# A change to a kernel

A Trainium2 kernel in raw Bass. Each change is traced through the code before it is run; then its result is given, and at the end why.

## The inputs

The reference program's inputs, by name, type and shape:

~~~text
L0_attn_x: float32 [4, 2048, 512]
L0_attn_ocr_context: float32 [4, 1024, 512]
L0_attn_Wq: float32 [512, 512]
L0_attn_bq: float32 [512]
L0_attn_Wk: float32 [512, 512]
L0_attn_bk: float32 [512]
L0_attn_Wv: float32 [512, 512]
L0_attn_bv: float32 [512]
L0_attn_Wo: float32 [512, 512]
L0_attn_bo: float32 [512]
L0_attn_ocr_bias: float32 [512]
L0_ffn_weight: float32 [512, 512]
L0_ffn_bias: float32 [512]
~~~

## The kernel

This version passes the check below. Parts that the changes do not touch are left out, as marked.

~~~python
import itertools
import math
from contextlib import ExitStack
import concourse.bass as bass
from concourse import mybir
F32 = mybir.dt.float32
F32R = mybir.dt.float32r
FP8 = mybir.dt.float8e4
ALU = mybir.AluOpType
ACT = mybir.ActivationFunctionType
AX = mybir.AxisListType
P = 128
D = 512
KB = D // P
B, S = 4, 2048
CH = 512
TT = CH // P
NCH = B * S // CH
QC = S // CH
HD = 32
HG = 4
NHG = D // (HG * HD)
NG = NHG * B
KT = S // P
SCALE = 1.0 / math.sqrt(HD)
BAND_R, BAND_V = 2, 0.1
EPS = 1e-5
FP6_MAX, QBLK, Q_EPS = 7.5, 32, 1e-30
NB = D // QBLK
NDEN = QC * HG * CH // P
GRID = 64.0
def keys_of(part_d, g):
    return part_d[QC * g:QC * (g + 1)].rearrange("u h t -> (u h t)").rearrange("(p n) -> p n", p=P)
def at_least(eng, sem, value):
    if isinstance(value, int) and value <= 0:
        return
    eng.wait_ge(sem, value)
def f32(ap):
    return ap.bitcast(F32)
def build(nc, x, wq, wk, wv, wo, bq, bk, bv, bo, ocr_bias, ffn_w, ffn_b, out):
    x_ch = x.rearrange("(c t p) d -> c p t d", t=TT, p=P)
    out_ch = out.rearrange("(c t p) d -> c p t d", t=TT, p=P)
    def dram(name, shape):
        return nc.dram_tensor(name, shape, F32, kind="Internal").ap()
    q_hi_d, q_lo_d = dram("q_hi_d", (NHG * NCH, P, CH)), dram("q_lo_d", (NHG * NCH, P, CH))
    k_hi_d, k_lo_d = dram("k_hi_d", (NHG * NCH, P, CH)), dram("k_lo_d", (NHG * NCH, P, CH))
    v_d = dram("v_d", (NHG * NCH, TT, P, P))
    xb_d = dram("xb_d", (NCH, P, TT, D))
    wo_hi_d, wo_lo_d = dram("wo_hi_d", (P, KB, D)), dram("wo_lo_d", (P, KB, D))
    wd_hi_d, wd_lo_d = dram("wd_hi_d", (P, KB, D)), dram("wd_lo_d", (P, KB, D))
    o_d = dram("o_d", (NHG * NCH, P, CH))
    sum_d = dram("sum_d", (NHG * NCH, HG, CH))
    rec_d = dram("rec_d", (NHG * NCH, HG, CH))
    ctx = ExitStack()
    with ctx:
        def sem(name):
            return ctx.enter_context(nc.semaphore(name))
        ident = ctx.enter_context(nc.sbuf_tensor("ident", [P, P], F32))
# ... lines 59 to 66 stand in the diff
    v.wait_ge(done, count)
    nc.vector.tensor_tensor(mom[:, 0, :], stats[:, :, 1], stats[:, :, 4], ALU.add).then_inc(done, 1)
    nc.vector.tensor_tensor(mom[:, 1, :], stats[:, :, 1], stats[:, :, 4], ALU.subtract).then_inc(done, 1)
    nc.vector.tensor_tensor(mom[:, 2, :], stats[:, :, 2], stats[:, :, 5], ALU.add).then_inc(done, 1)
    v.wait_ge(done, count + 3)
    nc.vector.tensor_scalar(mom[:, 0, :], mom[:, 0, :], 0.5, None, ALU.mult).then_inc(done, 1)
    nc.vector.tensor_tensor(mom[:, 1, :], mom[:, 1, :], mom[:, 1, :], ALU.mult).then_inc(done, 1)
    v.wait_ge(done, count + 5)
    nc.vector.scalar_tensor_tensor(out=mom[:, 3, :], in0=mom[:, 1, :], scalar=D / 4.0, in1=mom[:, 2, :],
                                   op0=ALU.mult, op1=ALU.add).then_inc(done, 1)
LN_STEPS = TT + 6
def project(nc, sem, ident, band_f, x_ch, wq, wk, wv, wo, bq, bk, bv, bo, ocr_bias, ffn_w,
# ... lines 79 to 92 left out
    RING = 4
    ctx = ExitStack()
    with ctx:
        def sb(name, shape, dt=F32):
            return ctx.enter_context(nc.sbuf_tensor(name, shape, dt))
        w_raw = sb("w_raw", [P, 3, KB, D])
        w_hi, w_lo = sb("w_hi", [P, 3, KB, D], F32R), sb("w_lo", [P, 3, KB, D], F32R)
        bias = sb("bias", [P, 3, NHG])
        bv_row = sb("bv_row", [P, D])
        xin, xhat = sb("xin", [P, TT, D]), sb("xhat", [P, TT, D])
        stats, mom = sb("stats", [P, TT, 6]), sb("mom", [P, 4, TT])
        std, rstd, eps = sb("std", [P, TT]), sb("rstd", [P, TT]), sb("eps", [P, 1])
# ... lines 105 to 107 left out
        bo_row, xb = sb("bo_row", [P, D]), sb("xb", [P, TT, D])
        wo_hi, wo_lo = sb("wo_hi", [P, KB, D], F32R), sb("wo_lo", [P, KB, D], F32R)
        wd_hi, wd_lo = sb("wd_hi", [P, KB, D], F32R), sb("wd_lo", [P, KB, D], F32R)
        fw_q, fw_d = sb("fw_q", [P, TT, D], FP8), sb("fw_d", [P, TT, D])
        peak, qs, qr = sb("w_peak", [P, TT, NB]), sb("w_qs", [P, TT, NB]), sb("w_qr", [P, TT, NB])
        fw, wo_raw = w_raw[:, 0], w_raw[:, 1]
        ps_t = ctx.enter_context(nc.psum_tensor("ps_t", [P, KB, CH], F32))
        ps_p = ctx.enter_context(nc.psum_tensor("ps_p", [P, RING, CH], F32))
        block = ctx.enter_context(nc.Block())
# ... lines 117 to 204 left out
            def normalise(c):
                v.wait_ge(std_ready, c + 1)
                nc.vector.reciprocal(rstd[:], std[:]).then_inc(rstd_ready, 1)
                at_least(v, turned, KB * c)
                v.wait_ge(rstd_ready, c + 1)
                for t in range(TT):
                    nc.vector.tensor_scalar(xhat[:, t, :], xin[:, t, :], mom[:, 0, t:t + 1], rstd[:, t:t + 1],
                                            ALU.subtract, ALU.mult).then_inc(xhat_ready, 1)
# ... lines 213 to 310 left out
        def _(pe):
            def turn(c):
                pe.wait_ge(xhat_ready, TT * c + TT)
                if not isinstance(c, int):
                    pe.wait_ge(wd_lo_done, KB)
                for k in range(KB):
                    for t in range(TT):
                        last = nc.tensor.transpose(ps_t[:, k, t * P:(t + 1) * P], xhat[:, t, k * P:(k + 1) * P], ident[:])
                    last.then_inc(turned, 1)
# ... lines 320 to 325 left out
            def products(c, n):
# ... lines 327 to 329 left out
                for k in range(KB):
# ... lines 331 to 336 left out
                    else:
                        toks = slice(n % TT * P, n % TT * P + P)
                        terms = ((x_hi[:, k, toks], w_hi[:, 2, k, :]), (x_hi[:, k, toks], w_lo[:, 2, k, :]),
                                 (x_lo[:, k, toks], w_hi[:, 2, k, :]))
                    for j, (lhs, rhs) in enumerate(terms):
                        last = nc.tensor.matmul(ps_p[:, n % RING], lhs, rhs, start=(k == 0 and j == 0),
# ... lines 343 to 348 left out
                    turn_weights()
                products(0, n)
            with pe.Fori(1, NCH) as c:
# ... lines 352 to 358 stand in the diff
    LEAD = 4
    ROWS = 3 * HD
    RING_S, RING_M = 3, 4
    MAXES = HG * TT * QC
# ... lines 363 to 372 stand in the diff
    v_loaded = [sem(f"v_loaded{i}") for i in range(QC)]
    ones_set, max_scored, max_taken, max_row, shift_loaded = (
        sem("ones_set"), sem("max_scored"), sem("max_taken"), sem("max_row"), sem("shift_loaded"))
    scored, p_ready, banded, paired = sem("scored"), sem("p_ready"), sem("banded"), sem("paired")
    merged = [sem(f"merged{i}") for i in range(CHAINS)]
    pv_done, sum_done, o_copied, sum_copied, o_out, sum_out = (
# ... lines 379 to 384 stand in the diff
        a, b = max(first, 0), min(last, CH)
        return (a, b, a - first) if a < b else None
    bands_to = list(itertools.accumulate(int(near(s) is not None) for s in range(ST)))
    def max_no(unit, j):
        return MAXES * unit + j + (unit - 1 + (j >= TURN_AFTER) if unit else 0)
    def turn_no(unit):
        return MAXES * (unit + 1) + unit + (TURN_AFTER if unit < NU - 1 else 0)
# ... lines 392 to 395 left out
    def turn_place(unit):
        return turn_no(unit) + (sums_before(unit + 1, TURN_AFTER) if unit < NU - 1 else NU - 2)
    def sum_place(unit):
        return max_place(unit + 2, SUM_AFTER) - 1 if unit < NU - 2 else MAXES * NU + NU + unit
    sum_places = {sum_place(unit): unit for unit in range(NU)}
    sums_to = list(itertools.accumulate(int(place in sum_places) for place in range(sum_place(NU - 1) + 1)))
# ... lines 402 to 407 stand in the diff
    with ctx:
        def sb(name, shape, dt=F32):
            return ctx.enter_context(nc.sbuf_tensor(name, shape, dt))
        q_st = sb("q_st", [P, QC, HG, CH], F32R)
        k_st = sb("k_st", [P, 2, QC, HG, CH], F32R)
        v_sb = sb("v_sb", [P, KT, P])
        p_sb = sb("p_sb", [P, SLOTS, HG, CH])
        pair = sb("pair", [P, PAIR_RING, HG, CH])
        ones = sb("ones", [P, HD])
        o_st, sum_st = sb("o_st", [P, CH]), sb("sum_st", [P, CH])
        den, rec = sb("den", [P, NDEN]), sb("rec", [P, NDEN])
# ... lines 419 to 427 stand in the diff
            def load_q(g, u):
                for r, part in enumerate((q_hi_d, q_hi_d, q_lo_d)):
                    sp.dma_start(f32(q_st[r * HD:(r + 1) * HD, u]),
                                 part[QC * g + u].rearrange("(h d) t -> d h t", d=HD)).then_inc(q_loaded[u], 16)
# ... lines 432 to 442 left out
            def store_o(unit):
                sp.wait_ge(o_copied, unit + 1)
                sp.dma_start(o_d[unit], o_st[:]).then_inc(o_out, 16)
            def store_sum(unit):
                sp.wait_ge(sum_copied, unit + 1)
                sp.dma_start(sum_d[unit], sum_st[::HD, :]).then_inc(sum_out, 16)
            def load_den(g):
                sp.wait_ge(sum_out, 16 * QC * (g + 1))
                sp.dma_start(den[:], keys_of(sum_d, g)).then_inc(den_loaded, 16)
# ... lines 452 to 457 stand in the diff
            for u in range(QC):
                load_v(0, u)
            put_shift(0)
            for unit in range(NU + 1):
                g, u = unit // QC, unit % QC
# ... lines 463 to 469 stand in the diff
                    if 0 < unit < NU and u == 0:
                        if kt == 10:
                            load_den(g - 1)
                        if kt == KT - 1:
# ... lines 474 to 481 left out
                    if g + 1 < NG:
# ... lines 483 to 488 left out
                        if u == QC - 1 and kt in (7, 11, 15):
                            n = (kt - 7) // 4
                            sp.wait_ge(pv_done, KT * unit + TT * (n + 1))
                            load_v(g + 1, n)
                    if 0 < g and u == 0 and kt == 1:
                        sp.wait_ge(scored, HG * (s - 1))
# ... lines 495 to 504 stand in the diff
                old = place - RING_M
                if old in sum_places:
                    pe.wait_ge(sum_copied, sum_places[old] + 1)
                else:
                    at_least(pe, max_taken, old + 1 - sums_to[max(old, 0)])
                return place % RING_M
# ... lines 511 to 520 left out
            def turn(unit):
                bank = free_bank(turn_place(unit))
                pe.wait_ge(max_row, unit + 1)
                nc.tensor.transpose(ps_m[0:HG * TT, bank, 0:P], neg_max[:], ident[:]).then_inc(max_scored, 1)
# ... lines 525 to 537 left out
            def weigh(s):
                unit, kt = s // KT, s % KT
                if kt == 0:
                    at_least(pe, o_copied, unit)
                if unit % QC == 0 and kt % TT == 0:
                    pe.wait_ge(v_loaded[kt // TT], 16 * (unit // QC + 1))
                pe.wait_ge(p_ready, HG * (s + 1))
# ... lines 545 to 559 stand in the diff
            def burst(s):
                if 3 <= s < ST + 3:
                    weigh(s - 3)
# ... lines 563 to 590 stand in the diff
                    act.wait_ge(pv_done, s - SLOTS + 1)
                    act.wait_ge(paired, (s - SLOTS) // 2 + 1)
                for h in range(HG):
                    if h == HG // 2 and unit > 0:
                        if kt == 1:
                            copy_o(unit - 1)
                        if kt == SUM_AT:
                            copy_sum(unit - 1)
# ... lines 599 to 606 stand in the diff
                n, col = j // (HG * TT), j % (HG * TT)
                v.wait_ge(max_scored, max_no(unit, j) + 1)
                nc.vector.tensor_reduce(part_max[:, unit % 2, col, n:n + 1], ps_m[:, max_place(unit, j) % RING_M, :],
                                        AX.X, ALU.max).then_inc(max_taken, 1)
            def rows(unit):
                v.wait_ge(max_taken, max_no(unit, MAXES - 1) + 1)
                nc.vector.tensor_reduce(neg_max[:], part_max[:, unit % 2], AX.X, ALU.max, negate=True).then_inc(max_row, 1)
            def turn(unit):
                v.wait_ge(max_scored, turn_no(unit) + 1)
                at_least(v, shift_loaded, 16 * unit)
                nc.vector.tensor_copy(shift[:], ps_m[0:HG * TT, turn_place(unit) % RING_M, 0:P]).then_inc(max_taken, 1)
# ... lines 618 to 624 left out
            def spread_band(s):
# ... lines 626 to 629 left out
                view = p_sb[:, s % SLOTS, :, q0:q1]
                factor = band_f[:, f0:f0 + q1 - q0].unsqueeze(1).to_broadcast([P, HG, q1 - q0])
                nc.vector.tensor_tensor(view, view, factor, ALU.mult).then_inc(banded, 1)
            def invert(g):
# ... lines 634 to 639 stand in the diff
            for j in range(HG * LEAD):
                ahead(1, j)
            for m in range(NM):
                for s in (2 * m, 2 * m + 1):
                    for h in range(HG):
                        ahead(*max_at(s, h))
# ... lines 646 to 657 stand in the diff
                s = 2 * m
                pool.wait_ge(p_ready, HG * (s + 2))
                if near(s) or near(s + 1):
# ... lines 661 to 666 left out
                nc.gpsimd.tensor_tensor(pair[:, m % PAIR_RING], p_sb[:, s % SLOTS], p_sb[:, (s + 1) % SLOTS],
                                        ALU.add).then_inc(paired, 1)
                if n >= CHAINS:
                    at_least(pool, merged[n % CHAINS], 16 * (merges_to(m) - 1))
# ... lines 671 to 926 stand in the diff
    import concourse.bacc as bacc
    from concourse.bass_utils import run_bass_kernel_spmd
    layout = {
        "x": np.ascontiguousarray(L0_attn_x).reshape(B * S, D),
# ... lines 931 to 945 left out
~~~

## The check

Each version is built for the chip and then run in the instruction-level simulator with its race detector on. The run must end, and the outputs must be finite and agree with the reference within bounds. A version can fail by a data race, a semaphore race, a deadlock, NaN or inf, wrong values, a read of memory that it has not written, or a refusal by the build. The simulator fills memory that was never written with NaN and refuses most reads of bytes that still belong to an earlier tile. The race detector takes semaphore waits and drains, with what follows from them, as order. Queue order serves between TensorE's matmuls and transposes, except in the row-tile case below; on another engine it does not order a compute instruction's write after an earlier compute instruction's read, whatever the distance. It also counts as data races, when nothing orders them, two engines on one PSUM bank and 32-partition quadrant, reads included; two matmuls from different row tiles of one tiling mode into one bank and quadrant; and two Pool instructions in which different Q7 cores both read or both write the same 16 partitions, the cores being counted from each operand's start partition. A wait on an engine's compute instruction covers its earlier compute instructions. Most reads of SBUF or PSUM bytes last written under another tensor's name are refused, padding included.

## Change 1, to the kernel above

~~~diff
--- before.py
+++ after.py
@@ -59,8 +59,8 @@
         band_f = ctx.enter_context(nc.sbuf_tensor("band_f", [P, P + 2 * BAND_R], F32))
         project(nc, sem, ident, band_f, x_ch, wq, wk, wv, wo, bq, bk, bv, bo, ocr_bias, ffn_w,
                 q_hi_d, q_lo_d, k_hi_d, k_lo_d, v_d, xb_d, wo_hi_d, wo_lo_d, wd_hi_d, wd_lo_d)
-        attend(nc, sem, ident, band_f, q_hi_d, q_lo_d, k_hi_d, k_lo_d, v_d, o_d, sum_d, rec_d, ffn_b, out_ch)
-        finish(nc, sem, ident, xb_d, wo_hi_d, wo_lo_d, wd_hi_d, wd_lo_d, o_d, sum_d, rec_d, out_ch)
+        attend_and_finish(nc, sem, ident, band_f, q_hi_d, q_lo_d, k_hi_d, k_lo_d, v_d, xb_d, wo_hi_d, wo_lo_d, wd_hi_d,
+                          wd_lo_d, o_d, sum_d, rec_d, ffn_b, out_ch)
 def blocks(ap):
     return ap.rearrange("p t (b k) -> p t b k", k=QBLK)
 def ln_variance(nc, v, done, count, stats, mom):
@@ -352,7 +352,8 @@
                 turn(c)
                 for n in range(NP):
                     products(c, n)
-def attend(nc, sem, ident, band_f, q_hi_d, q_lo_d, k_hi_d, k_lo_d, v_d, o_d, sum_d, rec_d, ffn_b, out_ch):
+def attend_and_finish(nc, sem, ident, band_f, q_hi_d, q_lo_d, k_hi_d, k_lo_d, v_d, xb_d, wo_hi_d, wo_lo_d, wd_hi_d,
+                      wd_lo_d, o_d, sum_d, rec_d, ffn_b, out_ch):
     NU = NG * QC
     ST = NU * KT
     NM = ST // 2
@@ -363,10 +364,11 @@
     TURN_AFTER = 8
     SLOTS = 6
     PAIRS = KT // 2
-    PAIR_RING = 6
-    CHAINS = 3
+    PAIR_RING = 5
+    CHAINS = 2
     MERGES = [(PAIRS - 1 - c) // CHAINS for c in range(CHAINS)]
     SUM_AT = 7
+    FIRST_OUT = 5
     SUM_AFTER = HG * (SUM_AT + LEAD) + HG // 2
     q_loaded = [sem(f"q_loaded{i}") for i in range(QC)]
     k_loaded = [sem(f"k_loaded{i}") for i in range(QC)]
@@ -379,6 +381,19 @@
         sem("pv_done"), sem("sum_done"), sem("o_copied"), sem("sum_copied"), sem("o_out"), sem("sum_out"))
     bias_out = sem("bias_out")
     den_loaded, den_inverted, rec_out = sem("den_loaded"), sem("den_inverted"), sem("rec_out")
+    wo_in, wd_in, o_in, xb_in = (
+        [sem(f"wo_in{i}") for i in range(2)], sem("wd_in"), [sem(f"o_in{i}") for i in range(2)],
+        [sem(f"xb_in{i}") for i in range(3)])
+    rec_in = sem("rec_in")
+    o_scaled, o_high, o_split = sem("o_scaled"), sem("o_high"), sem("o_split")
+    consts2 = sem("consts2")
+    out_projected, x1_ready, ln2_steps, std2_ready, rstd2_ready = (
+        sem("out_projected"), sem("x1_ready"), sem("ln2_steps"), sem("std2_ready"), sem("rstd2_ready"))
+    y_ready, quant, xd_ready, turned2, t_hi_done, t_lo_done = (
+        sem("y_ready"), sem("quant"), sem("xd_ready"), sem("turned2"), sem("t_hi_done"), sem("t_lo_done"))
+    ffn_done, res_ready = sem("ffn_done"), sem("res_ready")
+    out_done = [sem(f"out_done{i}") for i in range(2)]
+    QS = TT + 3
     def near(s):
         u, kt = s // KT % QC, s % KT
         first, last = kt * P - BAND_R - u * CH, kt * P + P + BAND_R - u * CH
@@ -402,6 +417,8 @@
     def max_at(s, m):
         at = HG * (s + KT + LEAD) + m
         return at // MAXES, at % MAXES
+    def sum_bank(unit):
+        return ps_m[:, sum_place(unit) % RING_M] if unit < NU - 1 else ps_t[:, 0]
     def merges_to(m):
         return MERGES[m % PAIRS % CHAINS] * (m // PAIRS) + m % PAIRS // CHAINS
     ctx = ExitStack()
@@ -419,9 +436,23 @@
         part_max = sb("part_max", [P, 2, HG * TT, QC])
         neg_max = sb("neg_max", [P, HG * TT])
         shift = sb("shift", [HG * TT, P], F32R)
-        ps_s = ctx.enter_context(nc.psum_tensor("ps_s", [P, RING_S, CH], F32))
-        ps_m = ctx.enter_context(nc.psum_tensor("ps_m", [P, RING_M, CH], F32))
-        ps_o = ctx.enter_context(nc.psum_tensor("ps_o", [P, CH], F32))
+        ps_a = ctx.enter_context(nc.psum_tensor("ps_a", [P, KB, CH], F32))
+        ps_b = ctx.enter_context(nc.psum_tensor("ps_b", [P, RING_M, CH], F32))
+        ps_s, ps_o, ps_m = ps_a[:, 0:RING_S], ps_a[:, RING_S], ps_b
+        o_first = sb("o_first", [P, NHG, CH])
+        o_hi, o_lo, o_rec = (k_st[:, 0, 0], q_st[:, 1]), (q_st[:, 0], q_st[:, 2]), f32(k_st[:, 0, 1])
+        wo_hi, wo_lo, wd_hi, wd_lo = k_st[:, 0, 2], k_st[:, 0, 3], k_st[:, 1, 0], k_st[:, 1, 1]
+        t_hi, t_lo = k_st[:, 1, 2], k_st[:, 1, 3]
+        x1 = (p_sb[:, 4], p_sb[:, 5], p_sb[:, 0])
+        y, xd, y_q = p_sb[:, 1], p_sb[:, 2], v_sb[:, 0:TT, :].bitcast(FP8)
+        res = (pair[:, 3], pair[:, 4])
+        def o_raw(c):
+            return p_sb[:, 3] if c > 1 and c % 2 == 0 else o_first
+        eps2 = sb("eps2", [P, 1])
+        peak, qs, qr = sb("peak", [P, TT, NB]), sb("qs", [P, TT, NB]), sb("qr", [P, TT, NB])
+        stats, mom = sb("stats2", [P, TT, 6]), sb("mom2", [P, 4, TT])
+        std, rstd, nmr = sb("std2", [P, TT]), sb("rstd2", [P, TT]), sb("nmr", [P, TT])
+        ps_t, ps_r = ps_a, ps_b
         block = ctx.enter_context(nc.Block())
         @block.sync
         def _(sp):
@@ -452,6 +483,19 @@
             def store_rec(g):
                 sp.wait_ge(den_inverted, g + 1)
                 sp.dma_start(keys_of(rec_d, g), rec[:]).then_inc(rec_out, 16)
+            o_by_chunk = o_d.rearrange("(g c) p t -> c p g t", g=NHG)
+            def load_o(c):
+                at_least(sp, o_split, NHG * (1 if c == 1 else c - 1))
+                sp.dma_start(o_raw(c)[:], o_by_chunk[c]).then_inc(o_in[c % 2], 16)
+            def load_rec(c):
+                at_least(sp, o_scaled, NHG * c)
+                sp.wait_ge(rec_out, 16 * (NG - QC + c // QC + 1))
+                for g in range(NHG):
+                    sp.dma_start(o_rec[:, g, :],
+                                 rec_d[g * NCH + c].unsqueeze(1).to_broadcast([HG, HD, CH])).then_inc(rec_in, 16)
+            def load_xb(c):
+                at_least(sp, res_ready, TT * (c - 2))
+                sp.dma_start(x1[c % 3], xb_d[c]).then_inc(xb_in[c % 3], 16)
             for u in range(QC):
                 load_q(0, u)
                 load_k(0, u)
@@ -463,7 +507,7 @@
                 for kt in range(KT):
                     s = KT * unit + kt
                     if unit > 0:
-                        if kt == 8:
+                        if kt == 8 and unit < NU:
                             store_sum(unit - 1)
                         if kt == 4:
                             store_o(unit - 1)
@@ -495,10 +539,44 @@
                         load_q(g, QC - 1)
                     if kt == KT - 2 and unit + 1 < NU:
                         put_shift(unit + 1)
+                    if unit == NU - QC and kt == 12:
+                        sp.wait_ge(scored, HG * KT * QC * (NG - 1))
+                        sp.dma_start(f32(wo_hi), wo_hi_d).then_inc(wo_in[0], 16)
+                        sp.dma_start(f32(wo_lo), wo_lo_d).then_inc(wo_in[1], 16)
+                        load_o(0)
+                        load_rec(0)
+                    if unit == NU - 1 and kt == 2:
+                        load_rec(1)
+                    if unit == NU - 1 and kt == 5:
+                        load_o(1)
+                    if unit == NU - 1 and kt == KT - 1:
+                        sp.wait_ge(pv_done, ST - 4)
+                        sp.wait_ge(paired, NM - 2)
+                        load_xb(0)
+            load_xb(1)
+            sp.wait_ge(scored, HG * ST)
+            sp.dma_start(f32(wd_hi), wd_hi_d).then_inc(wd_in, 16)
+            sp.dma_start(f32(wd_lo), wd_lo_d).then_inc(wd_in, 16)
+            sp.wait_ge(pv_done, ST)
+            sp.wait_ge(paired, NM)
+            load_xb(2)
+            for c in range(NCH):
+                if c + 2 < NCH:
+                    load_o(c + 2)
+                    load_rec(c + 2)
+                if c + 3 < NCH:
+                    load_xb(c + 3)
+                if c == 1:
+                    store_sum(NU - 1)
+                    load_den(NG - 1)
+                if c == 3:
+                    store_rec(NG - 1)
+            for i in range(2):
+                sp.wait_ge(out_done[i], 16 * (NCH // 2))
+            sp.wait_ge(bias_out, 16 * NCH)
             sp.wait_ge(o_out, 16 * NU)
             sp.wait_ge(sum_out, 16 * NU)
-            sp.wait_ge(bias_out, 16 * NCH)
-            sp.wait_ge(rec_out, 16 * (NG - 1))
+            sp.wait_ge(rec_out, 16 * NG)
         @block.tensor
         def _(pe):
             def free_bank(place):
@@ -545,15 +623,16 @@
                 if near(s):
                     pe.wait_ge(banded, bands_to[s])
                 for h in range(HG):
-                    last = nc.tensor.matmul(ps_o[h * HD:(h + 1) * HD, :], v_sb[:, kt, h * HD:(h + 1) * HD],
+                    last = nc.tensor.matmul(ps_a[h * HD:(h + 1) * HD, RING_S, :], v_sb[:, kt, h * HD:(h + 1) * HD],
                                             p_sb[:, s % SLOTS, h, :], start=(kt == 0), stop=(kt == KT - 1))
                 last.then_inc(pv_done, 1)
             def add_keys(unit):
-                bank = free_bank(sum_place(unit))
+                if unit < NU - 1:
+                    free_bank(sum_place(unit))
                 for n in range(PAIRS - CHAINS, PAIRS):
                     pe.wait_ge(merged[n % CHAINS], 16 * MERGES[n % CHAINS] * (unit + 1))
                     for h in range(HG):
-                        last = nc.tensor.matmul(ps_m[h * HD:(h + 1) * HD, bank, :], ones[:],
+                        last = nc.tensor.matmul(sum_bank(unit)[h * HD:(h + 1) * HD, :], ones[:],
                                                 pair[:, (PAIRS * unit + n) % PAIR_RING, h, :],
                                                 start=(n == PAIRS - CHAINS), stop=(n == PAIRS - 1))
                 last.then_inc(sum_done, 1)
@@ -563,28 +642,118 @@
                     weigh(s - 2)
                 if s >= KT and s % KT == SUM_AT:
                     add_keys(s // KT - 1)
+            def out_part(c, t, k):
+                if t == 0:
+                    pe.wait_ge(o_split, NHG * c + k + 1)
+                toks = slice(t * P, (t + 1) * P)
+                terms = ((o_hi[c % 2][:, k, toks], wo_hi[:, k, :]), (o_lo[c % 2][:, k, toks], wo_hi[:, k, :]),
+                         (o_hi[c % 2][:, k, toks], wo_lo[:, k, :]))
+                for j, (lhs, rhs) in enumerate(terms):
+                    if c == 0 and t == 0 and k == 0 and j != 1:
+                        pe.wait_ge(wo_in[j // 2], 16)
+                    last = nc.tensor.matmul(ps_r[:, t, :], lhs, rhs, start=(k == 0 and j == 0),
+                                            stop=(k == NHG - 1 and j == 2))
+                if k == NHG - 1:
+                    last.then_inc(out_projected, 1)
+            def between_scores(kt, h):
+                t, k = (kt - FIRST_OUT) // 2, (kt - FIRST_OUT) % 2 * 2 + h // 2
+                if h % 2 == 0 or not 0 <= t < TT:
+                    return
+                if k == 0:
+                    pe.wait_ge(max_taken, turn_no(NU - 1) + 1)
+                    if t == sum_place(NU - 2) % RING_M:
+                        pe.wait_ge(sum_copied, NU - 1)
+                out_part(0, t, k)
+            def out_project(c, tiles):
+                for t in tiles:
+                    if c == 1:
+                        pe.wait_ge(x1_ready, t + 1)
+                    if c > 1:
+                        pe.wait_ge(res_ready, TT * (c - 2) + t + 1)
+                    for k in range(NHG):
+                        out_part(c, t, k)
+            def turn_x(c):
+                pe.wait_ge(xd_ready, c + 1)
+                at_least(pe, t_lo_done, KB * c)
+                for k in range(KB):
+                    for t in range(TT):
+                        last = nc.tensor.transpose(ps_t[:, k, t * P:(t + 1) * P], xd[:, t, k * P:(k + 1) * P], ident[:])
+                    last.then_inc(turned2, 1)
+            def linear(c):
+                for t in range(TT):
+                    if c + 1 < NCH:
+                        pe.wait_ge(x1_ready, TT * (c + 1) + t + 1)
+                    else:
+                        pe.wait_ge(x1_ready, TT * c + t + 1)
+                        pe.wait_ge(res_ready, TT * (c - 1) + t + 1)
+                    for k in range(KB):
+                        if t == 0:
+                            pe.wait_ge(t_lo_done, KB * c + k + 1)
+                        toks = slice(t * P, (t + 1) * P)
+                        terms = ((t_hi[:, k, toks], wd_hi[:, k, :]), (t_hi[:, k, toks], wd_lo[:, k, :]),
+                                 (t_lo[:, k, toks], wd_hi[:, k, :]))
+                        for j, (lhs, rhs) in enumerate(terms):
+                            last = nc.tensor.matmul(ps_r[:, t, :], lhs, rhs, start=(k == 0 and j == 0),
+                                                    stop=(k == KB - 1 and j == 2))
+                    last.then_inc(ffn_done, 1)
             pe.wait_ge(ones_set, 3)
             for j in range(MAXES):
                 maximum(0, j)
             for j in range(HG * LEAD):
                 ahead(1, j)
-            for s in range(ST + SUM_AT + 1):
+            for s in range(ST + 2):
                 for h in range(HG):
                     if s % 2 == 1 and h == HG // 2:
                         burst(s)
                     if s < ST:
                         score(s, h)
                         ahead(*max_at(s, h))
+                        if s >= ST - KT:
+                            between_scores(s % KT, h)
+            for c in range(NCH):
+                if c + 1 < NCH:
+                    out_project(c + 1, (0, 1))
+                if c == 0:
+                    pe.wait_ge(o_copied, NU)
+                if c == 1:
+                    pe.wait_ge(sum_copied, NU)
+                turn_x(c)
+                if c + 1 < NCH:
+                    out_project(c + 1, (2, 3))
+                if c == 0:
+                    pe.wait_ge(wd_in, 32)
+                linear(c)
+                if c == 0:
+                    add_keys(NU - 1)
         @block.scalar
         def _(act):
             def copy_o(unit):
                 act.wait_ge(pv_done, KT * (unit + 1))
                 at_least(act, o_out, 16 * unit)
-                nc.scalar.activation(o_st[:], ps_o[:], ACT.Copy).then_inc(o_copied, 1)
+                nc.scalar.activation(o_st[:], ps_o, ACT.Copy).then_inc(o_copied, 1)
             def copy_sum(unit):
                 act.wait_ge(sum_done, unit + 1)
                 at_least(act, sum_out, 16 * unit)
-                nc.scalar.activation(sum_st[:], ps_m[:, sum_place(unit) % RING_M, :], ACT.Copy).then_inc(sum_copied, 1)
+                nc.scalar.activation(sum_st[:], sum_bank(unit), ACT.Copy).then_inc(sum_copied, 1)
+            def high(c):
+                for k in range(KB):
+                    act.wait_ge(turned2, KB * c + k + 1)
+                    if k == 0:
+                        at_least(act, ffn_done, TT * c)
+                    nc.scalar.activation(t_hi[:, k, :], ps_t[:, k, :], ACT.Copy).then_inc(t_hi_done, 1)
+            def normalise(c):
+                act.wait_ge(ln2_steps, LN_STEPS * c + LN_STEPS)
+                nc.scalar.activation(std[:], mom[:, 3, :], ACT.Sqrt, bias=eps2[:], scale=1.0 / D).then_inc(std2_ready, 1)
+                act.wait_ge(rstd2_ready, 2 * c + 2)
+                at_least(act, quant, QS * c)
+                for t in range(TT):
+                    nc.scalar.activation(y[:, t, :], x1[c % 3][:, t, :], ACT.Identity, bias=nmr[:, t:t + 1],
+                                         scale=rstd[:, t:t + 1]).then_inc(y_ready, 1)
+            def o_highs(c):
+                at_least(act, out_projected, TT * (c - 1))
+                for g in range(NHG):
+                    act.wait_ge(o_scaled, NHG * c + g + 1)
+                    nc.scalar.activation(o_hi[c % 2][:, g, :], o_raw(c)[:, g, :], ACT.Copy).then_inc(o_high, 1)
             for s in range(ST):
                 unit, kt = s // KT, s % KT
                 if s >= SLOTS:
@@ -599,8 +768,22 @@
                     act.wait_ge(scored, HG * s + h + 1)
                     nc.scalar.activation(p_sb[:, s % SLOTS, h, :], ps_s[:, (HG * s + h) % RING_S, :], ACT.Exp,
                                          scale=SCALE).then_inc(p_ready, 1)
+                if unit == NU - 1 and kt == 1:
+                    o_highs(0)
+                if unit == NU - 1 and kt == 7:
+                    o_highs(1)
             copy_o(NU - 1)
-            copy_sum(NU - 1)
+            act.wait_ge(consts2, 1)
+            act.wait_ge(paired, NM)
+            normalise(0)
+            for c in range(NCH):
+                high(c)
+                if c + 2 < NCH:
+                    o_highs(c + 2)
+                if c + 1 < NCH:
+                    normalise(c + 1)
+                if c == 0:
+                    copy_sum(NU - 1)
         @block.vector
         def _(v):
             def take(unit, j):
@@ -634,6 +817,69 @@
                 v.wait_ge(den_loaded, 16 * (g + 1))
                 at_least(v, rec_out, 16 * g)
                 nc.vector.reciprocal(rec[:], den[:]).then_inc(den_inverted, 1)
+            def quantise(c, between):
+                b3 = [P, TT, NB, QBLK]
+                for t in range(TT):
+                    v.wait_ge(y_ready, TT * c + t + 1)
+                    nc.vector.tensor_reduce(peak[:, t, :], y[:, t, :].rearrange("p (b k) -> p b k", k=QBLK), AX.X,
+                                            ALU.max, apply_absolute_value=True).then_inc(quant, 1)
+                between(0)
+                v.wait_ge(quant, QS * c + TT)
+                nc.vector.tensor_scalar(qs[:], peak[:], GRID / FP6_MAX, GRID * Q_EPS, ALU.mult, ALU.max).then_inc(quant, 1)
+                v.wait_ge(quant, QS * c + TT + 1)
+                nc.vector.reciprocal(qr[:], qs[:]).then_inc(quant, 1)
+                v.wait_ge(quant, QS * c + TT + 2)
+                nc.vector.tensor_tensor(blocks(y_q), blocks(y), qr[:].unsqueeze(3).to_broadcast(b3),
+                                        ALU.mult, saturate=False).then_inc(quant, 1)
+                between(1)
+                v.wait_ge(quant, QS * c + TT + 3)
+                at_least(v, turned2, KB * c)
+                nc.vector.tensor_tensor(blocks(xd), blocks(y_q), qs[:].unsqueeze(3).to_broadcast(b3),
+                                        ALU.mult).then_inc(xd_ready, 1)
+                between(2)
+            def low(c):
+                for k in range(KB):
+                    v.wait_ge(t_hi_done, KB * c + k + 1)
+                    nc.vector.tensor_tensor(t_lo[:, k, :], ps_t[:, k, :], f32(t_hi[:, k, :]),
+                                            ALU.subtract).then_inc(t_lo_done, 1)
+            def residual(c, tiles):
+                for t in tiles:
+                    if t == 0:
+                        v.wait_ge(xb_in[c % 3], 16 * (c // 3 + 1))
+                    v.wait_ge(out_projected, TT * c + t + 1)
+                    nc.vector.tensor_tensor(x1[c % 3][:, t, :], ps_r[:, t, :], x1[c % 3][:, t, :], ALU.add).then_inc(x1_ready, 1)
+                    v.wait_ge(x1_ready, TT * c + t + 1)
+                    nc.vector.bn_stats(stats[:, t, :], x1[c % 3][:, t, :]).then_inc(ln2_steps, 1)
+            def norm_factors(c):
+                ln_variance(nc, v, ln2_steps, LN_STEPS * c + TT, stats, mom)
+                v.wait_ge(std2_ready, c + 1)
+                nc.vector.reciprocal(rstd[:], std[:]).then_inc(rstd2_ready, 1)
+                v.wait_ge(rstd2_ready, 2 * c + 1)
+                nc.vector.scalar_tensor_tensor(out=nmr[:], in0=mom[:, 0, :], scalar=-1.0, in1=rstd[:],
+                                               op0=ALU.mult, op1=ALU.mult).then_inc(rstd2_ready, 1)
+            def last_sum(c, t):
+                if t == 0:
+                    at_least(v, out_done[c % 2], 16 * (c // 2))
+                v.wait_ge(ffn_done, TT * c + t + 1)
+                nc.vector.tensor_tensor(res[c % 2][:, t, :], ps_r[:, t, :], x1[c % 3][:, t, :], ALU.add).then_inc(res_ready, 1)
+            def scale_o(c):
+                v.wait_ge(o_in[c], 16)
+                v.wait_ge(rec_in, 16 * NHG * (c + 1))
+                for g in range(NHG):
+                    nc.vector.tensor_tensor(o_raw(c)[:, g, :], o_raw(c)[:, g, :], o_rec[:, g, :],
+                                            ALU.mult).then_inc(o_scaled, 1)
+            def o_low(c):
+                for g in range(NHG):
+                    v.wait_ge(o_high, NHG * c + g + 1)
+                    nc.vector.tensor_tensor(o_lo[c][:, g, :], o_raw(c)[:, g, :], f32(o_hi[c][:, g, :]),
+                                            ALU.subtract).then_inc(o_split, 1)
+            def last_unit(kt):
+                if kt == 3:
+                    o_low(0)
+                if kt == 6:
+                    scale_o(1)
+                if kt == 9:
+                    o_low(1)
             nc.vector.memset(ones[:], 1.0).then_inc(ones_set, 1)
             for j in range(MAXES):
                 take(0, j)
@@ -646,12 +892,36 @@
                         if h == 1 and s % 2 == 0 and s > 0:
                             spread_band(s - 2)
                             spread_band(s - 1)
+                    if s == KT * (NU - 1) - 2:
+                        scale_o(0)
+                    if s >= KT * (NU - 1):
+                        last_unit(s % KT)
                 if m % (QC * PAIRS) == 6 and m > PAIRS:
                     invert(m // (QC * PAIRS) - 1)
             spread_band(2 * NM - 2)
             spread_band(2 * NM - 1)
+            residual(0, range(TT))
+            norm_factors(0)
+            quantise(0, lambda j: None)
+            for n in range(CHAINS):
+                v.wait_ge(merged[n], 16 * MERGES[n] * NU)
+            for c in range(NCH):
+                if c + 1 < NCH:
+                    residual(c + 1, (0, 1))
+                low(c)
+                if c + 1 < NCH:
+                    residual(c + 1, (2, 3))
+                    norm_factors(c + 1)
+                    quantise(c + 1, lambda j: [last_sum(c, t) for t in ((0,), (1, 2), (3,))[j]])
+                else:
+                    for t in range(TT):
+                        last_sum(c, t)
+                if c == 2:
+                    invert(NG - 1)
         @block.gpsimd
         def _(pool):
+            nc.gpsimd.memset(eps2[:], EPS).then_inc(consts2, 1)
+            pool.wait_ge(consts2, 1)
             for i in range(2):
                 nc.gpsimd.memset(f32(k_st[ROWS:ROWS + 1, i]), 1.0).then_inc(ones_set, 1)
             for m in range(NM):
@@ -671,256 +941,26 @@
                     pool.wait_ge(paired, m + 1)
                     pool.dma_start(pair[:, m % PAIR_RING], pair[:, (m - CHAINS) % PAIR_RING],
                                    accum_op=ALU.add).then_inc(merged[n % CHAINS], 16)
-def finish(nc, sem, ident, xb_d, wo_hi_d, wo_lo_d, wd_hi_d, wd_lo_d, o_d, sum_d, rec_d, out_ch):
-    wo_in, wd_in, o_in, xb_in = (
-        [sem(f"wo_in{i}") for i in range(2)], sem("wd_in"), [sem(f"o_in{i}") for i in range(2)],
-        [sem(f"xb_in{i}") for i in range(2)])
-    rec_in = [sem(f"rec_in{i}") for i in range(2)]
-    o_scaled, o_high, o_split = sem("o_scaled"), sem("o_high"), sem("o_split")
-    den_in, den_turned, rec_last = sem("den_in"), sem("den_turned"), sem("rec_last")
-    consts2 = sem("consts2")
-    out_projected, x1_ready, ln2_steps, std2_ready, rstd2_ready = (
-        sem("out_projected"), sem("x1_ready"), sem("ln2_steps"), sem("std2_ready"), sem("rstd2_ready"))
-    y_ready, quant, xd_ready, turned2, t_hi_done, t_lo_done = (
-        sem("y_ready"), sem("quant"), sem("xd_ready"), sem("turned2"), sem("t_hi_done"), sem("t_lo_done"))
-    ffn_done, res_ready = sem("ffn_done"), sem("res_ready")
-    out_done = [sem(f"out_done{i}") for i in range(2)]
-    QS = TT + 3
-    ctx = ExitStack()
-    with ctx:
-        def sb(name, shape, dt=F32):
-            return ctx.enter_context(nc.sbuf_tensor(name, shape, dt))
-        wo_hi, wo_lo = sb("wo_hi2", [P, KB, D], F32R), sb("wo_lo2", [P, KB, D], F32R)
-        wd_hi, wd_lo = sb("wd_hi2", [P, KB, D], F32R), sb("wd_lo2", [P, KB, D], F32R)
-        o_hi, o_lo = sb("o_hi2", [P, 2, NHG, CH], F32R), sb("o_lo2", [P, 2, NHG, CH], F32R)
-        o_raw, o_rec = sb("o_raw", [P, 2, NHG, CH]), sb("o_rec", [P, 2, NHG, CH])
-        den, rec = sb("den2", [P, NDEN]), sb("rec2", [P, NDEN])
-        xb, x1 = sb("xb2", [P, 2, TT, D]), sb("x1", [P, 2, TT, D])
-        y, y_q, xd = sb("y", [P, TT, D]), sb("y_q", [P, TT, D], FP8), sb("xd", [P, TT, D])
-        t_hi, t_lo = sb("t_hi", [P, KB, CH], F32R), sb("t_lo", [P, KB, CH], F32R)
-        res = sb("res", [P, 2, TT, D])
-        eps2 = sb("eps2", [P, 1])
-        peak, qs, qr = sb("peak", [P, TT, NB]), sb("qs", [P, TT, NB]), sb("qr", [P, TT, NB])
-        stats, mom = sb("stats2", [P, TT, 6]), sb("mom2", [P, 4, TT])
-        std, rstd, nmr = sb("std2", [P, TT]), sb("rstd2", [P, TT]), sb("nmr", [P, TT])
-        ps_t = ctx.enter_context(nc.psum_tensor("ps_t2", [P, KB, CH], F32))
-        ps_r = ctx.enter_context(nc.psum_tensor("ps_r", [P, TT, CH], F32))
-        block = ctx.enter_context(nc.Block())
-        @block.sync
-        def _(sp):
-            o_by_chunk = o_d.rearrange("(g c) p t -> c p g t", g=NHG)
-            def load_o(c):
-                at_least(sp, o_split, NHG * (c - 1))
-                sp.dma_start(o_raw[:, c % 2], o_by_chunk[c]).then_inc(o_in[c % 2], 16)
-                if c == NCH - QC:
-                    sp.wait_ge(rec_last, 16)
-                for g in range(NHG):
-                    sp.dma_start(o_rec[:, c % 2, g, :],
-                                 rec_d[g * NCH + c].unsqueeze(1).to_broadcast([HG, HD, CH])).then_inc(rec_in[c % 2], 16)
-            def load_xb(c):
-                at_least(sp, x1_ready, TT * (c - 1))
-                sp.dma_start(xb[:, c % 2], xb_d[c]).then_inc(xb_in[c % 2], 16)
-            load_o(0)
-            sp.dma_start(f32(wo_hi[:]), wo_hi_d).then_inc(wo_in[0], 16)
-            sp.dma_start(f32(wo_lo[:]), wo_lo_d).then_inc(wo_in[1], 16)
-            load_xb(0)
-            sp.dma_start(den[:], keys_of(sum_d, NG - 1)).then_inc(den_in, 16)
-            load_o(1)
-            sp.dma_start(f32(wd_hi[:]), wd_hi_d).then_inc(wd_in, 16)
-            sp.dma_start(f32(wd_lo[:]), wd_lo_d).then_inc(wd_in, 16)
-            load_xb(1)
-            sp.wait_ge(den_turned, 1)
-            sp.dma_start(keys_of(rec_d, NG - 1), rec[:]).then_inc(rec_last, 16)
-            load_o(2)
-            load_o(3)
-            for c in range(NCH):
-                if c + 2 < NCH:
-                    load_xb(c + 2)
-                if c + 4 < NCH:
-                    load_o(c + 4)
-            for i in range(2):
-                sp.wait_ge(out_done[i], 16 * (NCH // 2))
-        @block.gpsimd
-        def _(pool):
-            nc.gpsimd.memset(eps2[:], EPS).then_inc(consts2, 1)
             def store(c):
                 pool.wait_ge(res_ready, TT * c + TT)
-                pool.dma_start(out_ch[c], res[:, c % 2], accum_op=ALU.add).then_inc(out_done[c % 2], 16)
-            for c in range(1, NCH):
-                if c > 3:
-                    store(c - 4)
+                pool.dma_start(out_ch[c], res[c % 2], accum_op=ALU.add).then_inc(out_done[c % 2], 16)
+            for c in range(2, NCH):
                 b = c % 2
-                if c == 1:
-                    pool.wait_ge(o_split, NHG)
+                if c == 2:
+                    pool.wait_ge(o_split, 2 * NHG)
                 pool.wait_ge(o_in[b], 16 * (c // 2 + 1))
-                pool.wait_ge(rec_in[b], 16 * NHG * (c // 2 + 1))
+                pool.wait_ge(rec_in, 16 * NHG * (c + 1))
                 for g in range(NHG):
-                    nc.gpsimd.tensor_tensor(o_raw[:, b, g, :], o_raw[:, b, g, :], o_rec[:, b, g, :],
+                    nc.gpsimd.tensor_tensor(o_raw(c)[:, g, :], o_raw(c)[:, g, :], o_rec[:, g, :],
                                             ALU.mult).then_inc(o_scaled, 1)
                 for g in range(NHG):
                     pool.wait_ge(o_high, NHG * c + g + 1)
-                    nc.gpsimd.tensor_tensor(o_lo[:, b, g, :], o_raw[:, b, g, :], f32(o_hi[:, b, g, :]),
+                    nc.gpsimd.tensor_tensor(o_lo[b][:, g, :], o_raw(c)[:, g, :], f32(o_hi[b][:, g, :]),
                                             ALU.subtract).then_inc(o_split, 1)
-            for c in range(NCH - 4, NCH):
+                if c > 2:
+                    store(c - 3)
+            for c in range(NCH - 3, NCH):
                 store(c)
-        @block.scalar
-        def _(act):
-            def high(c):
-                for k in range(KB):
-                    act.wait_ge(turned2, KB * c + k + 1)
-                    if k == 0:
-                        at_least(act, ffn_done, TT * c)
-                    nc.scalar.activation(t_hi[:, k, :], ps_t[:, k, :], ACT.Copy).then_inc(t_hi_done, 1)
-            def normalise(c):
-                act.wait_ge(ln2_steps, LN_STEPS * c + LN_STEPS)
-                nc.scalar.activation(std[:], mom[:, 3, :], ACT.Sqrt, bias=eps2[:], scale=1.0 / D).then_inc(std2_ready, 1)
-                act.wait_ge(rstd2_ready, 2 * c + 2)
-                at_least(act, quant, QS * c)
-                for t in range(TT):
-                    nc.scalar.activation(y[:, t, :], x1[:, c % 2, t, :], ACT.Identity, bias=nmr[:, t:t + 1],
-                                         scale=rstd[:, t:t + 1]).then_inc(y_ready, 1)
-            def o_highs(c):
-                at_least(act, out_projected, TT * (c - 1))
-                for g in range(NHG):
-                    act.wait_ge(o_scaled, NHG * c + g + 1)
-                    nc.scalar.activation(o_hi[:, c % 2, g, :], o_raw[:, c % 2, g, :], ACT.Copy).then_inc(o_high, 1)
-            o_highs(0)
-            act.wait_ge(consts2, 1)
-            o_highs(1)
-            normalise(0)
-            o_highs(2)
-            for c in range(NCH):
-                high(c)
-                if c + 1 < NCH:
-                    normalise(c + 1)
-                if c + 3 < NCH:
-                    o_highs(c + 3)
-        @block.vector
-        def _(v):
-            def quantise(c, between):
-                b3 = [P, TT, NB, QBLK]
-                for t in range(TT):
-                    v.wait_ge(y_ready, TT * c + t + 1)
-                    nc.vector.tensor_reduce(peak[:, t, :], y[:, t, :].rearrange("p (b k) -> p b k", k=QBLK), AX.X,
-                                            ALU.max, apply_absolute_value=True).then_inc(quant, 1)
-                between(0)
-                v.wait_ge(quant, QS * c + TT)
-                nc.vector.tensor_scalar(qs[:], peak[:], GRID / FP6_MAX, GRID * Q_EPS, ALU.mult, ALU.max).then_inc(quant, 1)
-                v.wait_ge(quant, QS * c + TT + 1)
-                nc.vector.reciprocal(qr[:], qs[:]).then_inc(quant, 1)
-                v.wait_ge(quant, QS * c + TT + 2)
-                nc.vector.tensor_tensor(blocks(y_q[:]), blocks(y[:]), qr[:].unsqueeze(3).to_broadcast(b3),
-                                        ALU.mult, saturate=False).then_inc(quant, 1)
-                between(1)
-                v.wait_ge(quant, QS * c + TT + 3)
-                at_least(v, turned2, KB * c)
-                nc.vector.tensor_tensor(blocks(xd[:]), blocks(y_q[:]), qs[:].unsqueeze(3).to_broadcast(b3),
-                                        ALU.mult).then_inc(xd_ready, 1)
-                between(2)
-            def low(c):
-                for k in range(KB):
-                    v.wait_ge(t_hi_done, KB * c + k + 1)
-                    nc.vector.tensor_tensor(t_lo[:, k, :], ps_t[:, k, :], f32(t_hi[:, k, :]),
-                                            ALU.subtract).then_inc(t_lo_done, 1)
-            def residual(c, tiles):
-                for t in tiles:
-                    if t == 0:
-                        v.wait_ge(xb_in[c % 2], 16 * (c // 2 + 1))
-                    v.wait_ge(out_projected, TT * c + t + 1)
-                    nc.vector.tensor_tensor(x1[:, c % 2, t, :], ps_r[:, t, :], xb[:, c % 2, t, :], ALU.add).then_inc(x1_ready, 1)
-                    v.wait_ge(x1_ready, TT * c + t + 1)
-                    nc.vector.bn_stats(stats[:, t, :], x1[:, c % 2, t, :]).then_inc(ln2_steps, 1)
-            def norm_factors(c):
-                ln_variance(nc, v, ln2_steps, LN_STEPS * c + TT, stats, mom)
-                v.wait_ge(std2_ready, c + 1)
-                nc.vector.reciprocal(rstd[:], std[:]).then_inc(rstd2_ready, 1)
-                v.wait_ge(rstd2_ready, 2 * c + 1)
-                nc.vector.scalar_tensor_tensor(out=nmr[:], in0=mom[:, 0, :], scalar=-1.0, in1=rstd[:],
-                                               op0=ALU.mult, op1=ALU.mult).then_inc(rstd2_ready, 1)
-            def last_sum(c, t):
-                if t == 0:
-                    at_least(v, out_done[c % 2], 16 * (c // 2))
-                v.wait_ge(ffn_done, TT * c + t + 1)
-                nc.vector.tensor_tensor(res[:, c % 2, t, :], ps_r[:, t, :], x1[:, c % 2, t, :], ALU.add).then_inc(res_ready, 1)
-            v.wait_ge(o_in[0], 16)
-            v.wait_ge(rec_in[0], 16 * NHG)
-            for g in range(NHG):
-                nc.vector.tensor_tensor(o_raw[:, 0, g, :], o_raw[:, 0, g, :], o_rec[:, 0, g, :],
-                                        ALU.mult).then_inc(o_scaled, 1)
-            for g in range(NHG):
-                v.wait_ge(o_high, g + 1)
-                nc.vector.tensor_tensor(o_lo[:, 0, g, :], o_raw[:, 0, g, :], f32(o_hi[:, 0, g, :]),
-                                        ALU.subtract).then_inc(o_split, 1)
-            v.wait_ge(den_in, 16)
-            nc.vector.reciprocal(rec[:], den[:]).then_inc(den_turned, 1)
-            residual(0, range(TT))
-            norm_factors(0)
-            quantise(0, lambda j: None)
-            for c in range(NCH):
-                if c + 1 < NCH:
-                    residual(c + 1, (0, 1))
-                low(c)
-                if c + 1 < NCH:
-                    residual(c + 1, (2, 3))
-                    norm_factors(c + 1)
-                    quantise(c + 1, lambda j: [last_sum(c, t) for t in ((0,), (1, 2), (3,))[j]])
-                else:
-                    for t in range(TT):
-                        last_sum(c, t)
-        @block.tensor
-        def _(pe):
-            def out_project(c, tiles):
-                for t in tiles:
-                    if c == 1:
-                        pe.wait_ge(x1_ready, t + 1)
-                    if c > 1:
-                        pe.wait_ge(res_ready, TT * (c - 2) + t + 1)
-                    for k in range(NHG):
-                        if t == 0:
-                            pe.wait_ge(o_split, NHG * c + k + 1)
-                        toks = slice(t * P, (t + 1) * P)
-                        terms = ((o_hi[:, c % 2, k, toks], wo_hi[:, k, :]), (o_lo[:, c % 2, k, toks], wo_hi[:, k, :]),
-                                 (o_hi[:, c % 2, k, toks], wo_lo[:, k, :]))
-                        for j, (lhs, rhs) in enumerate(terms):
-                            if c == 0 and t == 0 and k == 0 and j != 1:
-                                pe.wait_ge(wo_in[j // 2], 16)
-                            last = nc.tensor.matmul(ps_r[:, t, :], lhs, rhs, start=(k == 0 and j == 0),
-                                                    stop=(k == NHG - 1 and j == 2))
-                    last.then_inc(out_projected, 1)
-            def turn(c):
-                pe.wait_ge(xd_ready, c + 1)
-                at_least(pe, t_lo_done, KB * c)
-                for k in range(KB):
-                    for t in range(TT):
-                        last = nc.tensor.transpose(ps_t[:, k, t * P:(t + 1) * P], xd[:, t, k * P:(k + 1) * P], ident[:])
-                    last.then_inc(turned2, 1)
-            def linear(c):
-                for t in range(TT):
-                    if c + 1 < NCH:
-                        pe.wait_ge(x1_ready, TT * (c + 1) + t + 1)
-                    else:
-                        pe.wait_ge(x1_ready, TT * c + t + 1)
-                        pe.wait_ge(res_ready, TT * (c - 1) + t + 1)
-                    for k in range(KB):
-                        if t == 0:
-                            pe.wait_ge(t_lo_done, KB * c + k + 1)
-                        toks = slice(t * P, (t + 1) * P)
-                        terms = ((t_hi[:, k, toks], wd_hi[:, k, :]), (t_hi[:, k, toks], wd_lo[:, k, :]),
-                                 (t_lo[:, k, toks], wd_hi[:, k, :]))
-                        for j, (lhs, rhs) in enumerate(terms):
-                            last = nc.tensor.matmul(ps_r[:, t, :], lhs, rhs, start=(k == 0 and j == 0),
-                                                    stop=(k == KB - 1 and j == 2))
-                    last.then_inc(ffn_done, 1)
-            out_project(0, range(TT))
-            for c in range(NCH):
-                if c + 1 < NCH:
-                    out_project(c + 1, (0, 1))
-                turn(c)
-                if c + 1 < NCH:
-                    out_project(c + 1, (2, 3))
-                if c == 0:
-                    pe.wait_ge(wd_in, 32)
-                linear(c)
 def kernel(L0_attn_x, L0_attn_ocr_context, L0_attn_Wq, L0_attn_bq, L0_attn_Wk, L0_attn_bk, L0_attn_Wv,
            L0_attn_bv, L0_attn_Wo, L0_attn_bo, L0_attn_ocr_bias, L0_ffn_weight, L0_ffn_bias):
     import numpy as np
~~~

### Trace

**Step 1. Hunks in order.**
- `attend` and `finish` become one function with one `Block`.
- `PAIR_RING` goes 6→5 and `CHAINS` 3→2. `FIRST_OUT` and the finish semaphores are added; `rec_in` becomes one semaphore and `xb_in` three.
- `sum_bank` sends the last unit's sum to `ps_t[:, 0]`.
- PSUM becomes `ps_a` and `ps_b`. `o_first` and small tiles are added, and finish tiles become views of `k_st`, `q_st`, `p_sb`, `v_sb` and `pair`.
- SP gains `load_o`, `load_rec`, `load_xb`, prefetches and a chunk loop. The waits on `bias_out` and `o_out` stand at its end.
- PE gains `between_scores`, `out_project`, `turn_x` and `linear`, and `add_keys(NU - 1)` moves.
- ACT, DVE and Pool gain their finish parts. The old `finish` goes.

**Step 2. Space.** Large tiles: k_st 64 KiB, q_st 32, v_sb 8, p_sb 48, pair 40, o_first 8, o_st and sum_st 4, together 204 KiB = 208,896 B. Small: ones 128, den and rec 512, part_max 512, neg_max 64, shift 512, ident 512, band_f 528, eps2 4, peak/qs/qr 768, stats 96, mom 64, std/rstd/nmr 48, together 3,748. The total is 212,644 B. The Trainium skill (SBUF) gives about 208 KiB usable, about 212,800 B, so under 200 B remain, and rounding each tile to 32 B adds only 92. PSUM is 4 + 4 banks. It fits, narrowly.

**Step 3. Pair ring.** `MERGES` = [7//2, 6//2] = [3, 3]. Sum inputs are pairs 6 and 7 of a unit, whose slots are reused by pairs 8u+11 and 8u+12. Formerly the first input, pair 5, was reused at 8u+11 as well. Can `add_keys` come too late? It runs at step 16(u+1)+7, and pair 8u+11 covers steps +6 and +7, so nothing circular appears. The guards in lines 661 to 666 are left out; what is printed is consistent.

**Step 4. Prefetch over k_st.** At unit 60, kt 12, SP waits `scored` ≥ 4·16·4·15 = 3840, which covers all scores of groups 0 to 14. Group 15 has parity 1, so `k_st[:, 0]` is free for `wo_hi`, `wo_lo`, `o_rec` and `o_hi[0]`. `q_st[:, 0]`, `[:, 1]` and `[:, 2]` are written in unit 63, after units 60 to 62 were scored; ACT has waited on `scored`, and DVE follows through `o_high`. `wd` goes to parity 1 only after `scored` ≥ 4096.

**Step 5. p_sb reuse.** Slot 4 last holds s = 1018 and slot 5 s = 1019. `pv_done` ≥ 1020 and `paired` ≥ 510 cover both. Slots 0 and 3 (s = 1020 and 1023) are reused after `pv_done` ≥ 1024 and `paired` ≥ 512. `y` follows `copy_o(NU - 1)` and the `paired` wait. `y_q` is [P, 4, 128] fp32 recast to [P, 4, 512] FP8, written after all PV products. `res` uses pair slots 3 and 4, last holding m = 508 and 509; DVE waits on both `merged` semaphores at 16·3·64. Slots 0 and 1 (510 and 511) stay intact for the late sum.

**Step 6. PSUM.** `between_scores` opens at kt 5 with `max_taken` ≥ turn_no(63)+1 = 4160, all takes and turns. sum_place(62) = 4096+64+62 = 4222, bank 2; its sum is issued at kt 7, and t = 2 starts at kt 9 behind `sum_copied` ≥ 63. `turn_x(0)` waits `o_copied` ≥ 64, which also follows the last exponentials on ACT. `add_keys(63)` takes bank 0 of `ps_a` after `linear(0)`, which waited `t_lo_done`; `turn_x(1)` waits `sum_copied` ≥ 64. No bank meeting is found.

**Step 7. Progress.** `load_o(1)` needs `o_split` ≥ 4, from `o_low(0)` at DVE kt 3, fed by ACT after kt 1. `scale_o(1)` at kt 6 needs loads issued at kt 2 and kt 5. SP's c = 0 waits `res_ready` ≥ 4 after giving Pool chunk 2. SP's c = 1 waits `res_ready` ≥ 8 before `store_sum(63)`; `last_sum(1)` needs PE past `sum_copied` ≥ 64, which ACT gives after `normalise(1)` without SP. `invert(15)` follows DVE c = 2, `store_rec(15)` SP c = 3, and `load_rec(12)` comes at c = 10. `last_sum(2)` needs `out_done[0]` ≥ 16, from `store(0)` in Pool's c = 3. No cycle is seen.

**Step 8. Chunk buffers.** `load_o(4)` waits `o_split` ≥ 12, so chunk 2 has left slot 3. `load_rec(c)` waits `o_scaled` ≥ 4c, so shared `rec_in` never has two chunks in flight. `load_xb(3)` waits `res_ready` ≥ 4, the last read of `x1[0]`. Pool's `o_low` over `o_lo[b]` follows `o_high`, which ACT issues after `out_projected` ≥ 4(c−1).

**Step 9. DRAM reads once fenced by the block boundary.** `rec_d`: `load_rec(c)` waits `rec_out` ≥ 16(12+c//4+1), 256 for c ≥ 12, which is right. `sum_d`: `load_den(15)` waits `sum_out` ≥ 1024, also right. `o_d`: `load_o(c)` waits only on `o_split`. Which completions of `o_out` have been seen by then? `store_o(u)` waits `o_copied` ≥ u+1, and that copy followed `at_least(act, o_out, 16 * unit)`. For `load_o(0)` the last unit read is 48, long covered. For `load_o(14)` it is 62, covered because `copy_o(63)` waited `o_out` ≥ 1008.

**Step 10. The last chunk.** `load_o(15)`, issued at SP's c = 13, reads `o_by_chunk[15]`, units 15, 31, 47 and 63. `o_d[63]` is written by `store_o(63)` at unit 64, kt 4. Only `o_out` ≥ 1024 proves that it landed. ACT never asks for more than 1008, and the sole 1024 wait is `sp.wait_ge(o_out, 16 * NU)`, after the loop. The old version had that wait before `finish` began. Both DMAs are on SP, but the Trainium skill (DMA, "Two DMAs through the same engine are not ordered") says a shared queue is no substitute for the completion semaphore. The intervening `o_split` waits follow from other DMAs' semaphores, never from this store's.

**Step 11. Bias rows.** `store(c)` accumulates into `out_ch[c]` after waiting only `res_ready`. `bias_out` counts the 16 initial writes, and its only printed wait is likewise at SP's end. The issuing lines are left out, so an earlier fence cannot be excluded. The skill's warning on accumulating DMAs beside another write to the same bytes applies if none exists.

**Step 12. Weighing.** Buffer aliases, PSUM and progress hold up on the printed lines. The unfenced `o_d[63]` write and read is present on every schedule for a detector that goes by semaphores, although the long gap in time would keep the values right. The bias writes are a second possible case. The forecast is a DRAM data race; the doubt is whether the detector gives same-queue DMAs some order.

Verdict before the run: it fails with a data race (chance of passing: 36 in 100).

### Result

The version passed the check. It also gave the right result on a Trainium2 chip.

## Why change 1 passed

A near version failed with a data race:

~~~text
RaceCondition: Serialization hazard (Pool instruction with Q7 core 6 writing SBUF partitions 96-111 then Pool instruction with Q7 core 0 writing SBUF partitions 96-111): the earlier instruction is Pool instruction #29 and engine Pool is only synchronized with Pool instructions through #28 when the current instruction issues; two Q7 cores both reading, or both writing, the same 16 SBUF partitions at the same time can corrupt data and hang the Pool engine (seen on trn2 hardware). Make the Pool engine wait for the earlier instruction's completion before it issues the current one.
Earlier instruction:
[cut]
~~~

From that version to this one:

~~~diff
--- before.py
+++ after.py
@@ -922,4 +922,5 @@
         def _(pool):
             nc.gpsimd.memset(eps2[:], EPS).then_inc(consts2, 1)
+            pool.wait_ge(consts2, 1)
             for i in range(2):
                 nc.gpsimd.memset(f32(k_st[ROWS:ROWS + 1, i]), 1.0).then_inc(ones_set, 1)
~~~

The easiest place to break is the start of the Pool program. The change moves `nc.gpsimd.memset(eps2[:], EPS)` out of `finish` and puts it directly before the `k_st` memsets.

`eps2` is `[P, 1]` and starts at partition 0, so core 6 writes partitions 96-111. `k_st[ROWS:ROWS + 1, i]` starts at `ROWS` = 3·32 = 96. Counted from that start, core 0 writes there. The bytes are different, but two cores write the same 16 partitions.

The added `pool.wait_ge(consts2, 1)` waits for the first memset's completion before the next is issued. Without that line the near version was stopped with "Q7 core 6 writing SBUF partitions 96-111 then Pool instruction with Q7 core 0". The message does not quote the memsets, but the cores, the partitions and the one differing line fit this pair.

The rule comes from the message and the stated check. The Trainium skill (GPSIMD Engine Reference) adds that consecutive Pool instructions are no barrier between cores. The two `k_st` memsets both start at 96, so core 0 serves both. In the old code the `eps2` memset stood in the block of `finish`, away from the `k_st` memsets. The full version passed the simulator and was right on a chip.

The trace in hindsight. No step visited the head of the Pool program; step 1 named only "finish parts" and missed `pool.wait_ge(consts2, 1)`. Comparing start 0 with `ROWS` = 96 would have shown both the risk and the line that closes it.

Step 10 went wrong in saying that the intervening waits never cover the store of `o_d[63]`. `load_xb(1)` is issued on SP after `store_o(63)`, and both move 128 partitions, so k = 16. The Trainium skill (DMA: Bandwidth & Descriptors) says each engine's semaphore write lands only after every earlier write from that engine, across queues. `residual(1, ...)` waits `xb_in[1]` ≥ 16, and `o_split` ≥ 56, awaited by `load_o(15)`, follows from it through `x1_ready`, `linear`, `res_ready` and `out_projected`. So the store is covered on the chip by that rule. That the detector counts the same chain is likely; the run reported no race there.

Step 11's bias race is not in the passing version as far as its runs show; its issuing lines are not printed.

To carry over. When a Pool instruction is moved next to another, compare the start partitions of their operands and look for a completion wait or a drain if different cores both read or both write the same 16 partitions, even with disjoint bytes. Before calling a DMA store unfenced, check whether a later awaited DMA of the same queue used every SDMA engine that the store used.
